# A change to a kernel

A Trainium2 kernel in raw Bass. Each change is traced through the code before it is run; then its result is given, and at the end why.

## The reference

~~~python
import numpy as np
import jax
import jax.numpy as jnp
def _softmax(x, axis=-1):
    return jax.nn.softmax(x, axis=axis)
def _gelu(x):
    return jax.nn.gelu(x, approximate=True)
def _silu(x):
    return jax.nn.silu(x)
def _sigmoid(x):
    return jax.nn.sigmoid(x)
def _layernorm(x, axis=-1, eps=1e-05):
    m = jnp.mean(x, axis=axis, keepdims=True)
    v = jnp.var(x, axis=axis, keepdims=True)
    return (x - m) / jnp.sqrt(v + eps)
def _scatter_add(tgt, idx, src, axis=0):
    return tgt.at[idx].add(src)
def _segment_sum(src, seg, n):
    return jax.ops.segment_sum(src, seg, n)
kernel_name = 'mk_gnn_resnorm_d2_gnn_r32_b1bfe8'
def setup_inputs(seed: int=0):
    np.random.seed(seed)
    _w = jnp.asarray
    def _rec_inputs():
        import jax
        import jax.numpy as jnp
        _gk = jax.random.key(seed)
        x = -0.0004402 + 1 * jax.random.normal(jax.random.fold_in(_gk, 1), (3125, 16), jnp.float32)
        src = jax.random.randint(jax.random.fold_in(_gk, 2), (100000,), 0, 3125, jnp.int32)
        dst = jnp.minimum((3125 * jax.random.uniform(jax.random.fold_in(_gk, 3), (100000,)) ** 2.0).astype(jnp.int32), 99999)
        _o = jnp.argsort(dst, stable=True)
        src = src[_o]
        dst = dst[_o]
        edge_attr_16 = -3.57403e-05 + 0.999761 * jax.random.normal(jax.random.fold_in(_gk, 12), (100000, 16), jnp.float32)
        return (x, src, dst, edge_attr_16)
    x, src, dst, edge_attr_16 = _rec_inputs()
    def _L0_gnn_setup():
        import jax, jax.numpy as jnp
        import numpy as np
        N_NODES = 30000
        N_EDGES = 9375
        IN_FEATS = 16
        OUT_FEATS = 16
        EDGE_DIM = 16
        key = jax.random.key(seed)
        ks = jax.random.split(key, 8)
        feat = jax.random.normal(ks[0], (N_NODES, IN_FEATS), dtype=jnp.float32)
        efeat = jax.random.normal(ks[1], (N_EDGES, EDGE_DIM), dtype=jnp.float32)
        W_msg = jax.random.normal(ks[2], (EDGE_DIM, IN_FEATS * OUT_FEATS), dtype=jnp.float32) * 0.1
        b_msg = jnp.zeros((IN_FEATS * OUT_FEATS,), dtype=jnp.float32)
        W_attn = jax.random.normal(ks[3], (EDGE_DIM, IN_FEATS * OUT_FEATS), dtype=jnp.float32) * 0.1
        b_attn = jnp.zeros((IN_FEATS * OUT_FEATS,), dtype=jnp.float32)
        src = jax.random.randint(ks[4], (N_EDGES,), 0, N_NODES, dtype=jnp.int32)
        dst = jax.random.randint(ks[5], (N_EDGES,), 0, N_NODES, dtype=jnp.int32)
        return {'feat': feat, 'efeat': efeat, 'W_msg': W_msg, 'b_msg': b_msg, 'W_attn': W_attn, 'b_attn': b_attn, 'src': src, 'dst': dst}
    _L0_gnn_all = _L0_gnn_setup()
    _L0_gnn_in = {k: v for k, v in _L0_gnn_all.items() if k in ('W_msg', 'b_msg', 'W_attn', 'b_attn')}
    del _L0_gnn_all
    def _L1_gnn_setup():
        import jax, jax.numpy as jnp
        import numpy as np
        N_NODES = 6250
        N_EDGES = 100000
        F_IN = 16
        N_CLASSES = 16
        def _gin_conv(x, src, dst, eps, wa, ba, wb, bb, n_nodes):
            agg = jax.ops.segment_sum(x[src], dst, num_segments=n_nodes)
            h = (1.0 + eps) * x + agg
            h = jax.nn.relu(h @ wa + ba) @ wb + bb
            return h
        key = jax.random.key(seed)
        ks = jax.random.split(key, 8)
        s = 1.0 / np.sqrt(F_IN)
        return {'x': jax.random.normal(ks[0], (N_NODES, F_IN), dtype=jnp.float32), 'edge_index': jax.random.randint(ks[1], (2, N_EDGES), 0, N_NODES, dtype=jnp.int32), 'eps1': jnp.zeros((), dtype=jnp.float32), 'w1a': jax.random.normal(ks[2], (F_IN, 16), dtype=jnp.float32) * s, 'b1a': jnp.zeros((16,), dtype=jnp.float32), 'w1b': jax.random.normal(ks[3], (16, 16), dtype=jnp.float32) * 0.25, 'b1b': jnp.zeros((16,), dtype=jnp.float32), 'eps2': jnp.zeros((), dtype=jnp.float32), 'w2a': jax.random.normal(ks[4], (16, N_CLASSES), dtype=jnp.float32) * 0.25, 'b2a': jnp.zeros((N_CLASSES,), dtype=jnp.float32), 'w2b': jax.random.normal(ks[5], (N_CLASSES, N_CLASSES), dtype=jnp.float32) * 0.25, 'b2b': jnp.zeros((N_CLASSES,), dtype=jnp.float32)}
    _L1_gnn_all = _L1_gnn_setup()
    _L1_gnn_in = {k: v for k, v in _L1_gnn_all.items() if k in ('eps1', 'w1a', 'b1a', 'w1b', 'b1b', 'eps2', 'w2a', 'b2a', 'w2b', 'b2b')}
    del _L1_gnn_all
    return {'x': x, 'src': src, 'dst': dst, 'edge_attr_16': edge_attr_16, 'L0_gnn_W_msg': _L0_gnn_in['W_msg'], 'L0_gnn_b_msg': _L0_gnn_in['b_msg'], 'L0_gnn_W_attn': _L0_gnn_in['W_attn'], 'L0_gnn_b_attn': _L0_gnn_in['b_attn'], 'L1_gnn_eps1': _L1_gnn_in['eps1'], 'L1_gnn_w1a': _L1_gnn_in['w1a'], 'L1_gnn_b1a': _L1_gnn_in['b1a'], 'L1_gnn_w1b': _L1_gnn_in['w1b'], 'L1_gnn_b1b': _L1_gnn_in['b1b'], 'L1_gnn_eps2': _L1_gnn_in['eps2'], 'L1_gnn_w2a': _L1_gnn_in['w2a'], 'L1_gnn_b2a': _L1_gnn_in['b2a'], 'L1_gnn_w2b': _L1_gnn_in['w2b'], 'L1_gnn_b2b': _L1_gnn_in['b2b']}
def reference(x, src, dst, edge_attr_16, L0_gnn_W_msg, L0_gnn_b_msg, L0_gnn_W_attn, L0_gnn_b_attn, L1_gnn_eps1, L1_gnn_w1a, L1_gnn_b1a, L1_gnn_w1b, L1_gnn_b1b, L1_gnn_eps2, L1_gnn_w2a, L1_gnn_b2a, L1_gnn_w2b, L1_gnn_b2b):
    import jax
    import jax.numpy as jnp
    def _L0_gnn_ref(feat, efeat, W_msg, b_msg, W_attn, b_attn, src, dst):
        import jax, jax.numpy as jnp
        import numpy as np
        N_NODES = 30000
        N_EDGES = 9375
        IN_FEATS = 16
        OUT_FEATS = 16
        EDGE_DIM = 16
        N, in_f = feat.shape
        E = efeat.shape[0]
        w_m = (efeat @ W_msg + b_msg).reshape(E, in_f, -1)
        w_a = (efeat @ W_attn + b_attn).reshape(E, in_f, -1)
        h_src = feat[src][:, :, None]
        e1 = w_m * h_src
        e2 = w_a * h_src
        seg_max = jax.ops.segment_max(e2, dst, num_segments=N)
        ex = jnp.exp(e2 - seg_max[dst])
        denom = jax.ops.segment_sum(ex, dst, num_segments=N)
        attn = ex / denom[dst]
        ft = jax.ops.segment_sum(e1 * attn, dst, num_segments=N)
        return ft.sum(axis=1)
    def _L1_gnn_ref(x, edge_index, eps1, w1a, b1a, w1b, b1b, eps2, w2a, b2a, w2b, b2b):
        import jax, jax.numpy as jnp
        import numpy as np
        N_NODES = 6250
        N_EDGES = 100000
        F_IN = 16
        N_CLASSES = 16
        def _gin_conv(x, src, dst, eps, wa, ba, wb, bb, n_nodes):
            agg = jax.ops.segment_sum(x[src], dst, num_segments=n_nodes)
            h = (1.0 + eps) * x + agg
            h = jax.nn.relu(h @ wa + ba) @ wb + bb
            return h
        src, dst = (edge_index[0], edge_index[1])
        n = x.shape[0]
        h = jax.nn.relu(_gin_conv(x, src, dst, eps1, w1a, b1a, w1b, b1b, n))
        h = _gin_conv(h, src, dst, eps2, w2a, b2a, w2b, b2b, n)
        return jax.nn.log_softmax(h, axis=1)
    edge_index = jnp.stack([src, dst])
    x = _layernorm(x + _L0_gnn_ref(x, edge_attr_16, L0_gnn_W_msg, L0_gnn_b_msg, L0_gnn_W_attn, L0_gnn_b_attn, src, dst), axis=-1)
    x = _layernorm(x + _L1_gnn_ref(x, edge_index, L1_gnn_eps1, L1_gnn_w1a, L1_gnn_b1a, L1_gnn_w1b, L1_gnn_b1b, L1_gnn_eps2, L1_gnn_w2a, L1_gnn_b2a, L1_gnn_w2b, L1_gnn_b2b), axis=-1)
    return x
_drawn_inputs = setup_inputs
def setup_inputs(seed=0):
    import zlib
    import numpy as np
    out = dict(_drawn_inputs(seed))
    spreads = {'L0_gnn_b_msg': (0.0, 0.1),
     'L0_gnn_b_attn': (0.0, 0.1),
     'L1_gnn_b1a': (0.0, 0.8),
     'L1_gnn_b1b': (0.0, 0.549),
     'L1_gnn_b2a': (0.0, 2.0),
     'L1_gnn_b2b': (0.0, 2.0)}
    factors = {}
    for name, (base, spread) in spreads.items():
        noise = np.random.default_rng([zlib.crc32(name.encode()), seed]).standard_normal(out[name].shape)
        drawn = base * np.exp(spread * noise) if base else spread * noise
        out[name] = jnp.asarray(drawn.astype(out[name].dtype))
    for name, factor in factors.items():
        out[name] = (out[name] * factor).astype(out[name].dtype)
    return out
~~~

## The kernel

This version passes the check below. Parts that the changes do not touch are left out, as marked.

~~~python
from contextlib import ExitStack
import concourse.bass as bass
from concourse import mybir
F32 = mybir.dt.float32
BF16 = mybir.dt.bfloat16
FP16 = mybir.dt.float16
I32 = mybir.dt.int32
ALU = mybir.AluOpType
ACT = mybir.ActivationFunctionType
AX = mybir.AxisListType
P = 128
N = 3125
E = 100000
F = 16
C = F * F
NT = -(-N // P)
NP = NT * P
G = 8
PAIRS = G // 2
GROUPS = (E + N * (G - 1)) // G
T = -(-GROUPS // (3 * P)) * 3
S = T * P
ROW = 100
KROWS = 100
SR = 256
SROWS = -(-E // SR)
STEPS = -(-(T + NT) // 4) * 4
WIN = 20
NW = NP // WIN
WG = 16
CW = WIN * NT
EU = 3
UNITS = -(-E // (EU * P))
RT = E // (EU * P) + NW
RC = -(-RT // P)
LOOPS = ((E // G) // (3 * P) + 1, T // 3)
JOINS = ((E // G // P + NT + 3) // 4, STEPS // 4)
CH = 3 * P
BIG = 1.0e30
FAR = 3.0e38
HBLK = G * P
NBLK = -(-E // HBLK)
HST = 5
HCH = 7
HPRE = 9
HSTEPS = 96
PREP = 8
PP = 125
PC = E // PP // PREP
EPS = 1e-5
EXACT = 256
BLOCKS = [(n0, min(512, NP - n0)) for n0 in range(0, NP, 512)]
NB = len(BLOCKS)
assert NBLK <= HSTEPS + 2 and HSTEPS <= 3 * LOOPS[0] and GROUPS <= S and PP * PC * PREP == E and NW % WG == 0 and NW * WIN == NP
def ge(eng, sema, value):
    if not isinstance(value, int) or value > 0:
        eng.wait_ge(sema, value)
def program(nc, x, src, dst, ef, w_msg, b_msg, w_att, b_att, gin, out):
    with ExitStack() as ctx:
        def sem(name):
            return ctx.enter_context(nc.semaphore(name))
        def sb(name, shape, dt, at=ctx):
            return at.enter_context(nc.sbuf_tensor(name, shape, dt))
        def dram(name, shape, dt):
            return nc.dram_tensor(name, shape, dt).ap()
        edge_rows = dram("edge_rows", (E + G, ROW), BF16)
        h_rows = dram("h_rows", (NBLK * HBLK, F), F32)
        dst_rows = dram("dst_rows", (SROWS + 1, SR), I32)
        src_rows = dram("src_rows", (SROWS + 1, SR), I32)
        start_row_d = dram("start_row_d", (NP + 8,), F32)
        g0_row_d = dram("g0_row_d", (NP,), F32)
        slot_row_d = dram("slot_row_d", (NP,), F32)
        group_table = dram("group_table", (S, 4), F32)
# ... lines 74 to 78 left out
        quad = ctx.enter_context(nc.psum_tensor("quad", [P, 4, 512], F32))
        bank = [quad[:, i, :] for i in range(4)] + [ctx.enter_context(nc.psum_tensor(f"bank{i}", [P, 512], F32)) for i in range(4, 8)]
# ... lines 81 to 95 left out
        h_stage = sb("h_stage", [P, HST, G, F], F32)
        setup = ExitStack()
        r_a = sb("r_a", [1, NP + 8], F32, setup)
        r_b = sb("r_b", [1, NP], F32, setup)
        r_c = sb("r_c", [1, NP], F32, setup)
        r_g = sb("r_g", [1, NP], F32, setup)
        r_i = sb("r_i", [1, NP], I32, setup)
        ef_in = sb("ef_in", [PP, 2, PC, F], F32, setup)
        resid = sb("resid", [PP, PC, F], F32, setup)
        rows = sb("rows", [PP, 2, PC, ROW], BF16, setup)
        node_id = sb("node_id", [P, NT], F32, setup)
        pads = sb("pads", [P, 512], F32, setup)
        pad_end = sb("pad_end", [1, 8], F32, setup)
        r_row = sb("r_row", [1, NW + 1], F32, setup)
        win_no = sb("win_no", [1, NW + 1], F32, setup)
        pads_i = sb("pads_i", [1, SR], I32, setup)
        found_r = sb("found_r", [P, NT], F32, setup)
        found_i = sb("found_i", [P, NT], I32, setup)
# ... lines 114 to 122 left out
        tables = ExitStack()
# ... lines 124 to 137 left out
        estf = sb("estf", [P, T], F32, tables)
        eslot = sb("eslot", [P, T, G], F32, tables)
        wf = sb("wf", [F + 1, F, 2, F], F32, tables)
        wh = sb("wh", [F + 1, 3, 2 * C], BF16, tables)
        wflag = sb("wflag", [1, F, 2, F], BF16, tables)
        kst = sb("kst", [1, STEPS], F32, tables)
        kcmp = sb("kcmp", [1, STEPS, NT], F32, tables)
        kwin = sb("kwin", [1, STEPS], F32, tables)
        tile_hot = sb("tile_hot", [T, STEPS], F32, tables)
        kt_i = sb("kt_i", [1, NT], I32, tables)
        kt_f = sb("kt_f", [1, NT], F32, tables)
        last_tile = sb("last_tile", [1, 1], F32, tables)
        past_win = sb("past_win", [P, RC, NW + 1], BF16, tables)
        iter_win = sb("iter_win", [P, RC], F32, tables)
        unit_f = sb("unit_f", [P, RC], F32, tables)
        unit_q = sb("unit_q", [P, RC, EU], F32, tables)
        unit_i = sb("unit_i", [P, RC, EU], I32, tables)
        er = sb("er", [P, 2, RC, EU * P], I32, tables)
        eh = sb("eh", [P, RC, EU * P], I32, tables)
        tables.close()
        setup.close()
        levels = ExitStack()
        mt = sb("mt", [P, 2, S], F32, levels)
        level1 = ExitStack()
        blk = sb("blk", [P, 3, G, ROW], BF16, level1)
        eft = sb("eft", [KROWS, 3, G, P], BF16, level1)
        hb = sb("hb", [P, 3, G, F], F32, level1)
        em = sb("em", [P, 3, G, F, 2, F], F32, level1)
        mx = sb("mx", [P, 2, F, F], F32, level1)
        spb = sb("spb", [P, 3, 3 * C], F32, level1)
        estc = sb("estc", [P, 3], I32, level1)
        est_i = sb("est_i", [P, T + 1], I32, level1)
        gate = sb("gate", [P, (T + 1) * G], BF16, level1)
# ... lines 171 to 247 left out
            "y_ready out_done zero_ready x_zero iters_bcast units_ready src_out left_made acc_zero tile_hot_ready step_owners left_ready "
            "left_or left_out left_past any_ready any_turned flag_ready zeros_out left_in left_ps left_kept "
            "sums_out extra_in agg_ready h_ready iotas_ready fetched").split()]
        ef_ld = [sem(f"ef_ld{i}") for i in range(2)]
        rows_out = [sem(f"rows_out{i}") for i in range(2)]
        blk_in = [sem(f"blk_in{i}") for i in range(3)]
        h_in = [sem(f"h_in{i}") for i in range(3)]
        spill_out = [sem(f"spill_out{i}") for i in range(3)]
        md_in = [sem(f"md_in{i}") for i in range(4)]
        src_ld = [sem(f"src_ld{i}") for i in range(2)]
        h_got = [sem(f"h_got{i}") for i in range(HST)]
        h_out = [sem(f"h_out{i}") for i in range(HST)]
        def blocks_by(t):
            return min(NBLK, HPRE + 89 * t // 96)
        def load_src(eng, c):
            n = min(HCH, E // HBLK - c * HCH)
            part = src[c * HCH * HBLK:(c * HCH + n) * HBLK].rearrange("(c p j) -> p c j", p=P, j=G)
            eng.dma_start(src_ring[:, c % 2, 0:n, :], part).then_inc(src_ld[c % 2], 16)
            if n < HCH:
                rest = E - (c * HCH + n) * HBLK
                eng.dma_start(src_ring[0:rest // G, c % 2, n, :], src[E - rest:E].rearrange("(p j) -> p j", j=G)).then_inc(src_ld[c % 2], 16)
        def scores(b, j, n):
            return em[:, b, j:j + n, :, 0, :].rearrange("p j i o -> p (j i) o")
        def messages(b, j, n):
            return em[:, b, j:j + n, :, 1, :].rearrange("p j i o -> p (j i) o")
        def loops(eng):
            return eng.value_load(counts[0:1, 0:1], min_val=LOOPS[0] - 3, max_val=LOOPS[1] - 3) + 3
        def joins(eng):
            return eng.value_load(counts[0:1, 1:2], min_val=JOINS[0] - 3, max_val=JOINS[1] - 3) + 3
        def dense_windows(eng):
            return eng.value_load(counts[0:1, 2:3], min_val=0, max_val=NW - 1) + 1
        def window_iters(engine, v):
            return nc.values_load_multi_w_load_instructions(win_iter[0:1, bass.ds(WG * v, WG + 1)], [engine], min_val=0,
                                                            max_val=RT)[1]
        block = ctx.enter_context(nc.Block())
        @block.sync
        def _(sp):
# ... lines 285 to 293 left out
            sp.dma_start(src_rows[0:SROWS - 1, :], src[0:(SROWS - 1) * SR].rearrange("(r c) -> r c", c=SR)).then_inc(src_out, 16)
            sp.dma_start(src_rows[SROWS - 1:SROWS, 0:last], src[(SROWS - 1) * SR:E].rearrange("(a c) -> a c", a=1)).then_inc(src_out, 16)
            sp.dma_start(src_rows[SROWS - 1:SROWS, last:SR], pads_i[0:1, 0:SR - last]).then_inc(src_out, 16)
            sp.dma_start(src_rows[SROWS:SROWS + 1, :], pads_i[0:1, :]).then_inc(src_out, 16)
            sp.dma_start(group_table.rearrange("(t p) k -> t (p k)", p=P), pads[0:T, 0:4 * P]).then_inc(x_out, 16)
            sp.dma_start(edge_rows[E:E + G, :].rearrange("(a e) r -> a (e r)", a=1),
                         pads[0:1, 0:G * ROW // 2].bitcast(BF16)).then_inc(x_out, 16)
            def keep_h(n):
                sp.wait_ge(h_got[n % HST], 16 * G * (n // HST + 1))
                sp.dma_start(h_rows[n * HBLK:(n + 1) * HBLK, :].rearrange("(p j) f -> p (j f)", p=P),
                             h_stage[:, n % HST, :, :].rearrange("p j f -> p (j f)")).then_inc(h_out[n % HST], 16)
                if n % HCH == HCH - 1 and n // HCH + 2 < NBLK // HCH:
                    load_src(sp, n // HCH + 2)
            sp.wait_ge(start_kept, 1)
            sp.dma_start(start_row_d[0:NP].rearrange("(t p) -> t p", p=P), start_t[:, :]).then_inc(start_out, 16)
            sp.dma_start(start_row_d[NP:NP + 8].rearrange("(a p) -> a p", a=1), pad_end[0:1, :]).then_inc(start_out, 16)
            sp.wait_ge(start_out, 32)
# ... lines 311 to 338 left out
            def spill(t, b):
                sp.wait_ge(sums_kept, t + 1)
                sp.dma_start(group_sums[bass.ds(t, 1)].rearrange("a p c -> p (a c)"), spb[:, b, :]).then_inc(spill_out[b], 16)
            for n in range(8, HPRE):
                keep_h(n)
# ... lines 344 to 358 left out
            def load(k, b):
                ge(sp, node_ps, k - 3)
                sp.nop(nofuse=True)
                tile = sp.value_load(step_tile[0:1, bass.ds(k, 1)], min_val=0, max_val=T - 1)
                sp.dma_start(md[:, b, :], group_sums[bass.ds(tile, 1)].rearrange("a p c -> p (a c)")).then_inc(md_in[b], 16)
# ... lines 364 to 411 left out
        def _(pool):
            done = [0]
            def link(ins):
                done[0] += 1
                ins.then_inc(pool_step, 1)
                pool.wait_ge(pool_step, done[0])
            def iota(t, pattern, channel=0):
                link(pool.iota(t, pattern, base=0, channel_multiplier=channel, allow_small_or_imprecise_dtypes=True))
# ... lines 420 to 435 left out
            def collect(n):
                k, c = n % HST, n // HCH
                if n % HCH == 0:
                    pool.wait_ge(src_ld[c % 2], 16 * (c // 2 + 1) if (c + 1) * HCH * HBLK <= E else 16 * (c // 2 + 2))
                ge(pool, h_out[k], 16 * (n // HST))
                for j in range(G):
                    pool.indirect_dma_start(h_stage[:, k, j, :], None, x,
                                            bass.IndirectOffsetOnAxis(ap=src_ring[:, c % 2, n % HCH, j:j + 1], axis=0)).then_inc(h_got[k], 16)
            pool.wait_ge(rows_found, 1)
            pool.wait_ge(pad_out, 64)
            for t in range(NT):
                pool.indirect_dma_start(srow[:, t, :], None, dst_rows,
                                        bass.IndirectOffsetOnAxis(ap=found_i[:, t:t + 1], axis=0)).then_inc(search_in, 16)
            for n in range(6):
                collect(n)
# ... lines 451 to 460 left out
            pool.wait_ge(scatter_ready, 1)
            pool.wait_ge(x_out, 32)
            for t in range(NT):
                pool.indirect_dma_start(group_table, bass.IndirectOffsetOnAxis(ap=slot_i[:, t:t + 1], axis=0),
# ... lines 465 to 467 left out
            for c in range(RC):
                for q in range(EU):
                    for k, ids in enumerate((src_rows, dst_rows)):
                        pool.indirect_dma_start(er[:, k, c, q * P:(q + 1) * P], None, ids.rearrange("r (h e) -> (r h) e", e=P),
                                                bass.IndirectOffsetOnAxis(ap=unit_i[:, c, q:q + 1], axis=0)).then_inc(er_in, 16)
            for n in range(6, HPRE):
                collect(n)
            pool.wait_ge(tables_ready, 1)
            base = done[0]
            def fetch(t, b, index, rows):
                ge(pool, rows_turned, t - 2)
                pool.nop(nofuse=True)
                pool.indirect_dma_start(blk[:, b, :, :].rearrange("p g r -> p (g r)"), None, edge_rows,
                                        bass.IndirectOffsetOnAxis(ap=index, axis=0)).then_inc(blk_in[b], 16)
                ge(pool, slot_scored, PAIRS * (t - 2))
                pool.nop(nofuse=True)
                pool.indirect_dma_start(hb[:, b, :, :].rearrange("p g f -> p (g f)"), None, h_rows[0:rows, :],
                                        bass.IndirectOffsetOnAxis(ap=index, axis=0)).then_inc(h_in[b], 16)
            def fetch_early(t):
                if t < NBLK:
                    pool.wait_ge(h_out[t % HST], 16 * (t // HST + 1))
                fetch(t, t % 3, est_i[:, t:t + 1], HBLK * (t + 1 if t < NBLK else NBLK))
            def fetch_late(t, b, i):
                pool.wait_ge(blk_in[b], 16 * i)
                pool.wait_ge(h_in[b], 16 * i)
                pool.nop(nofuse=True)
                pool.tensor_copy(estc[:, b:b + 1], est_i[:, bass.ds(t, 1)]).then_inc(pool_step, 1)
                pool.wait_ge(pool_step, base + t - HSTEPS)
                pool.nop(nofuse=True)
                fetch(t, b, estc[:, b:b + 1], HBLK * NBLK)
            fetch_early(0)
            for t in range(HSTEPS):
                fetch_early(t + 1)
                for n in range(blocks_by(t), blocks_by(t + 1)):
                    collect(n)
            n3 = loops(pool)
            n4 = joins(pool)
            pool.wait_ge(h_out[(NBLK - 1) % HST], 16 * ((NBLK - 1) // HST + 1))
            with pool.Fori(HSTEPS // 3, n3) as i:
                for b in range(3):
                    fetch_late(3 * i + b + 1, (b + 1) % 3, i if b < 2 else i + 1)
            pool.wait_ge(blk_in[0], 16 * n3 + 16)
            pool.wait_ge(h_in[0], 16 * n3 + 16)
            pool.nop(nofuse=True)
            pool.sem_inc(fetched, 1)
            pool.wait_ge(fence_in, 16)
            past = -(-(S + 1) * 2 // (8 * C)) + 1
            pool.memset(acc[:, past:NT + 1, :], 0.0).then_inc(acc_zero, 1)
            pool.wait_ge(scans_ready, 1)
            pool.memset(acc[:, 2:past, :], 0.0).then_inc(acc_zero, 1)
            pool.wait_ge(mc_done, 4 * n4)
            pool.nop(nofuse=True)
# ... lines 520 to 524 left out
        def _(pe):
# ... lines 526 to 537 left out
            pe.matmul(bank[6][:, 0:STEPS], ones_row[0:1, :], kwin[0:1, :], start=True, stop=True)
            pe.matmul(bank[6][:, STEPS:2 * STEPS], ones_row[0:1, :], kst[0:1, :], start=True, stop=True).then_inc(wk_bcast, 1)
            pe.wait_ge(carry_ready, 1)
            pe.transpose(bank[3][0:4, 0:T], carry[:, :], identf[0:T, 0:T]).then_inc(carry_turned, 1)
# ... lines 542 to 547 left out
            pe.wait_ge(tile_hot_ready, 1)
            pe.matmul(bank[6][:, 2 * STEPS:3 * STEPS], gs[:, 0, :], tile_hot[:, :], start=True, stop=True).then_inc(step_owners, 1)
            pe.wait_ge(er_ready, 1)
            for k in range(2):
# ... lines 552 to 558 left out
            def turn(t, b):
                pe.wait_ge(flag_done, t + 1)
                ge(pe, eft_done, t)
                for j in range(G):
                    mm = pe.transpose(turned[0:KROWS, j * P:(j + 1) * P], blk[:, b, j, 0:KROWS], identb[:, :])
                mm.then_inc(rows_turned, 1)
            def message(t, b, j):
                if j == 0:
                    pe.wait_ge(eft_done, t + 1)
                if j % 2 == 0:
                    ge(pe, slot_scored, PAIRS * t + j // 2 - 1)
                mm = pe.matmul(bank[j % 4][:, :], eft[:, b, j, :], wst[:, :], start=True, stop=True)
                if j % 2 == 1:
                    mm.then_inc(slot_product, 1)
            def total(t, b, j):
                if j == 0:
                    ge(pe, sums_kept, t)
                if j % 4 == 0:
                    pe.wait_ge(weighed, 2 * t + j // 4 + 1)
                mm = pe.matmul(bank[5][:, :], identf[:, :], em[:, b, j, :, :, :].rearrange("p i a o -> p (i a o)"),
                               start=(j == 0), stop=(j == G - 1))
                if j == G - 1:
                    mm.then_inc(sum_done, 1)
            def turn_max(t, b):
                pe.wait_ge(max_taken, 4 * t + 4)
                ge(pe, max_kept, t)
                for h in range(2):
                    mm = pe.transpose(bank[6][:, h * P:(h + 1) * P], spb[:, b, h * P:(h + 1) * P], identf[:, :])
                mm.then_inc(max_turned, 1)
            def step(t, b, before=3, left=3):
                def totals(*slots):
                    for j in slots:
                        if before >= 2:
                            total(t - 2, (b + 1) % 3, j)
                totals(0, 1, 2)
                if before >= 1:
                    turn_max(t - 1, (b + 2) % 3)
                totals(3)
                for j in (4, 5):
                    message(t, b, j)
                totals(4)
                for j in (6, 7):
                    message(t, b, j)
                totals(5)
                if left >= 2:
                    turn(t + 2, (b + 2) % 3)
                totals(6)
                for j in range(4):
                    if left >= 1:
                        message(t + 1, (b + 1) % 3, j)
                totals(7)
# ... lines 610 to 626 left out
            def turn_back(k, b):
                pe.wait_ge(mc_done, k + 1)
                ge(pe, sub_done, k - 3)
                for h in range(2):
                    mm = pe.transpose(bank[b][:, h * P:(h + 1) * P], mc[:, b, h, :], identf[:, :])
                mm.then_inc(node_max_turned, 1)
            def to_nodes(k, b):
                pe.wait_ge(wmul_done, k + 1)
                ge(pe, node_add, k - 3)
                pe.matmul(bank[4 + b][:, :], own_hot[:, b, :], md[:, b, C:3 * C], start=True, stop=True).then_inc(node_ps, 1)
            def join(k, b, more=True):
                if more:
                    turn_back(k + 2, (b + 2) % 4)
                to_nodes(k, b)
# ... lines 641 to 670 left out
            def left_products(c):
                with pe.If(some == 1):
                    hw = dense_windows(pe)
                    with pe.Fori(0, hw) as w:
                        pe.wait_ge(left_made, hw * c + w + 1)
                        for h in range(NT):
                            mm = pe.matmul(bank[6][0:3 * F, 0:WIN], xs[:, h, :, :].rearrange("p a f -> p (a f)"),
                                           left[:, :].rearrange("p (n h) -> p h n", h=NT)[:, h, :], start=(h == 0), stop=(h == NT - 1))
                        mm.then_inc(left_ps, 1)
            pe.wait_ge(win_ev, NW)
            pe.wait_ge(gin_in, 16 * 16)
            def neighbours(c, q):
                k, (n0, n) = c * NB + q, BLOCKS[q]
                ge(pe, xt_ev, k - 1)
                for t in range(n0 // P, (n0 + n) // P):
                    mm = pe.transpose(bank[k % 2][0:F, t * P - n0:t * P - n0 + P], (x1, hn)[c][:, t, :], identf[:, :])
                mm.then_inc(xt_ps, 1)
                ge(pe, conv_ev, k - 1)
                for h in range(NT):
                    mm = pe.matmul(bank[2 + k % 2][0:3 * F, 0:n], xs[:, h, :, :].rearrange("p a f -> p (a f)"), cnt[:, h, n0:n0 + n],
                                   start=(h == 0), stop=(h == NT - 1))
                mm.then_inc(conv_ps, 1)
            def map_first(c, q):
                k, (n0, n) = c * NB + q, BLOCKS[q]
                pe.wait_ge(conv_ev, k + 1)
                pe.wait_ge(agg_ready, k + 1)
                pe.wait_ge(xt_ev, k + 1)
                ge(pe, hid_ev, k - 1)
                pe.matmul(bank[4 + k % 2][0:F, 0:n], gw[:, c, :], agg[:, k % 2, 0:n], start=True, stop=False)
                pe.matmul(bank[4 + k % 2][0:F, 0:n], gwe[:, c, :], xt[:, k % 2, 0:n], start=False, stop=True).then_inc(hid_ps, 1)
            def map_second(c, q):
                k, (n0, n) = c * NB + q, BLOCKS[q]
                pe.wait_ge(hid_ev, k + 1)
                for t in range(n0 // P, (n0 + n) // P):
                    mm = pe.matmul(bank[7][:, t * F:(t + 1) * F], ut[:, k % 2, t * P - n0:(t + 1) * P - n0], gb[:, c, :],
                                   start=True, stop=True)
                mm.then_inc(map2, 1)
# ... lines 708 to 713 left out
                    if q >= 2:
                        map_second(c, q - 2)
                    if 1 <= q <= NB:
                        map_first(c, q - 1)
        @block.scalar
        def _(act):
            ef_v = ef.rearrange("(p c e) f -> p c (e f)", p=PP, c=PREP)
            rows_v = edge_rows[0:E, :].rearrange("(p c e) r -> p c (e r)", p=PP, c=PREP)
            for c in range(2):
                load_src(act, c)
            for c in range(2):
                act.dma_start(ef_in[:, c, :, :].rearrange("p e f -> p (e f)"), ef_v[:, c]).then_inc(ef_ld[c], 16)
            act.wait_ge(pre_fill, 2)
            def raise_rows(c):
                b = c % 2
                act.wait_ge(ef_ld[b], 16 * (c // 2 + 1))
                ge(act, rows_out[b], 16 * (c // 2))
                act.activation(rows[:, b, :, 0:3 * F].rearrange("p e (k f) -> p e k f", k=3),
                               ef_in[:, b, :, :].unsqueeze(2).to_broadcast([PP, PC, 3, F]), ACT.Copy).then_inc(rows_high, 1)
                act.wait_ge(rows_resid, c + 1)
                act.activation(rows[:, b, :, 3 * F:5 * F].rearrange("p e (k f) -> p e k f", k=2),
                               resid[:, :, :].unsqueeze(2).to_broadcast([PP, PC, 2, F]), ACT.Copy).then_inc(rows_mid, 1)
                if c + 2 < PREP:
                    act.wait_ge(rows_high, c + 1)
                    act.dma_start(ef_in[:, b, :, :].rearrange("p e f -> p (e f)"), ef_v[:, c + 2]).then_inc(ef_ld[b], 16)
                act.wait_ge(rows_done, c + 1)
                act.dma_start(rows_v[:, c], rows[:, b, :, :].rearrange("p e r -> p (e r)")).then_inc(rows_out[b], 16)
            for c in range(5):
                raise_rows(c)
            act.wait_ge(fill_ready, 3)
            act.dma_start(wf[0:F, :, 0, :], w_att.rearrange("k (i o) -> k i o", i=F)).then_inc(w_in, 16)
            act.dma_start(wf[0:F, :, 1, :], w_msg.rearrange("k (i o) -> k i o", i=F)).then_inc(w_in, 16)
            act.dma_start(wf[F:F + 1, :, 0, :], b_att.rearrange("(a i o) -> a i o", a=1, i=F)).then_inc(w_in, 16)
# ... lines 747 to 756 left out
            def flags(t, b, i):
                act.wait_ge(blk_in[b], 16 * (i + 1))
                act.nop(nofuse=True)
                act.activation(blk[:, b, :, KROWS - 1], gate[:, bass.ds(t * G, G)], ACT.Relu).then_inc(flag_done, 1)
            def keep_turned(t, b):
                act.wait_ge(rows_turned, t + 1)
                ge(act, slot_product, PAIRS * (t - 2))
                act.activation(eft[:, b, :, :].rearrange("p g e -> p (g e)"), turned[0:KROWS, :], ACT.Copy).then_inc(eft_done, 1)
            def exps(t, b):
                for q in range(2):
                    act.wait_ge(shifted, 2 * t + q + 1)
                    act.activation(scores(b, 4 * q, 4), scores(b, 4 * q, 4), ACT.Exp).then_inc(exp_done, 1)
            def keep_max(t, b):
                act.wait_ge(max_turned, t + 1)
                act.nop(nofuse=True)
                act.activation(mt[:, :, bass.ds(t * P, P)], bank[6][:, 0:2 * P].rearrange("p (h g) -> p h g", h=2),
                               ACT.Copy).then_inc(max_kept, 1)
            def keep_sums(t, b, i):
                act.wait_ge(sum_done, t + 1)
                ge(act, spill_out[b], 16 * i)
                act.activation(spb[:, b, C:3 * C], bank[5][:, :], ACT.Copy).then_inc(sums_kept, 1)
            def step(t, b, i, before=3, left=3):
                if left >= 2:
                    keep_turned(t + 2, (b + 2) % 3)
                if before >= 1:
                    keep_max(t - 1, (b + 2) % 3)
                if before >= 2:
                    keep_sums(t - 2, (b + 1) % 3, i - 1 if b < 2 else i)
                exps(t, b)
                if left >= 3:
                    flags(t + 3, b, i + 1)
# ... lines 788 to 804 left out
            def maxima(k, b):
                ge(act, node_max_turned, k - 3)
                act.nop(nofuse=True)
                tile = act.value_load(step_tile[0:1, bass.ds(k, 1)], min_val=0, max_val=T - 1)
                act.nop(nofuse=True)
                act.activation(mc[:, b, :, :], mt[:, :, bass.ds(tile * P, P)], ACT.Copy).then_inc(mc_done, 1)
            def factors(k, b):
                act.wait_ge(sub_done, k + 1)
                act.activation(md[:, b, 0:C], md[:, b, 0:C], ACT.Exp).then_inc(wexp_done, 1)
# ... lines 814 to 867 left out
        def _(dve):
            done = [0]
            def link(ins):
                done[0] += 1
                ins.then_inc(dve_step, 1)
                dve.wait_ge(dve_step, done[0])
            dve.wait_ge(const_ready, 4)
            dve.wait_ge(in_last, 16)
            dve.tensor_copy(rl_f[:, 0:SROWS], rl_i[:, :]).then_inc(last_ready, 1)
            dve.wait_ge(last_bcast, 1)
            link(dve.tensor_copy(rl_b[:, :], bank[0][:, 0:SROWS]))
            link(dve.tensor_tensor(less[:, :, :], rl_b[:, :].unsqueeze(1).to_broadcast([P, NT, SROWS]),
                                   node_id[:, :].unsqueeze(2).to_broadcast([P, NT, SROWS]), ALU.is_lt))
# ... lines 881 to 885 left out
            def split_rows(c):
                b = c % 2
                dve.wait_ge(rows_high, c + 1)
                ge(dve, rows_mid, c)
                ge(dve, rows_done, c)
                dve.tensor_tensor(resid[:, :, :], ef_in[:, b, :, :], rows[:, b, :, 0:F], ALU.subtract).then_inc(rows_resid, 1)
                dve.wait_ge(rows_mid, c + 1)
                dve.tensor_tensor(rows[:, b, :, 5 * F:6 * F], resid[:, :, :], rows[:, b, :, 3 * F:4 * F],
                                  ALU.subtract).then_inc(rows_done, 1)
# ... lines 895 to 1024 left out
            for c in range(2):
                dve.wait_ge(rows_out[c], 16 * PREP // 2)
            dve.sem_inc(tables_ready, 1)
            n3 = loops(dve)
            n4 = joins(dve)
            with dve.Fori(n3, T // 3 + 1) as i:
                for h in range(2):
                    dve.tensor_scalar(mt[:, h, bass.ds((i - 1) * CH, CH)], w500[:, 0:1].to_broadcast([P, CH]), 0.0, -BIG,
                                      ALU.mult, ALU.add)
            def score(t, b, q):
                dve.wait_ge(slot_product, PAIRS * t + q + 1)
                dve.tensor_tensor(em[:, b, 2 * q:2 * q + 2, :, :, :].rearrange("p j i a o -> p (j i) (a o)"),
                                  quad[:, 2 * q % 4:2 * q % 4 + 2, :].rearrange("p j (i c) -> p (j i) c", i=F),
                                  hb[:, b, 2 * q:2 * q + 2, :].rearrange("p j i -> p (j i)").unsqueeze(2).to_broadcast([P, 2 * F, 2 * F]),
                                  ALU.mult).then_inc(slot_scored, 1)
            def weigh(t, b, q):
                dve.wait_ge(exp_done, 2 * t + q + 1)
                dve.tensor_tensor(messages(b, 4 * q, 4), messages(b, 4 * q, 4), scores(b, 4 * q, 4), ALU.mult).then_inc(weighed, 1)
            def raise_empty(t, b, i):
                dve.wait_ge(h_in[b], 16 * (i + 1))
                dve.nop(nofuse=True)
                dve.tensor_tensor(hb[:, b, :, :], hb[:, b, :, :],
                                  gate[:, bass.ds(t * G, G)].unsqueeze(2).to_broadcast([P, G, F]), ALU.max).then_inc(h_ready, 1)
            def step(t, b, i, before=3):
                dve.wait_ge(h_ready, t + 1)
                ge(dve, sum_done, t - 2)
                for q in range(3):
                    score(t, b, q)
                halves = mx[:, :, :, :].rearrange("p j i o -> p (j i) o")
                dve.wait_ge(slot_scored, PAIRS * t + 2)
                dve.tensor_tensor(halves, scores(b, 0, 2), scores(b, 2, 2), ALU.max).then_inc(max_taken, 1)
                score(t, b, 3)
                for q in range(2):
                    if q == 1 and before >= 1:
                        weigh(t - 1, (b + 2) % 3, 0)
                    dve.wait_ge(slot_scored, PAIRS * t + 3 + q)
                    dve.wait_ge(max_taken, 4 * t + q + 1)
                    dve.tensor_tensor(halves, halves, scores(b, 4 + 2 * q, 2), ALU.max).then_inc(max_taken, 1)
                if before >= 1:
                    weigh(t - 1, (b + 2) % 3, 1)
                dve.wait_ge(max_taken, 4 * t + 3)
                ge(dve, max_turned, t - 2)
                ge(dve, spill_out[b], 16 * i)
                dve.tensor_tensor(spb[:, b, 0:C].rearrange("p (i o) -> p i o", i=F), mx[:, 0, :, :], mx[:, 1, :, :],
                                  ALU.max).then_inc(max_taken, 1)
                raise_empty(t + 1, (b + 1) % 3, i if b < 2 else i + 1)
                dve.wait_ge(max_taken, 4 * t + 4)
                for q in range(2):
                    slots = em[:, b, 4 * q:4 * q + 4, :, 0, :]
                    dve.tensor_tensor(slots, slots, spb[:, b, 0:C].rearrange("p (i o) -> p i o", i=F).unsqueeze(1)
                                      .to_broadcast([P, 4, F, F]), ALU.subtract).then_inc(shifted, 1)
            raise_empty(0, 0, 0)
            for t in range(3):
# ... lines 1078 to 1083 left out
            dve.wait_ge(fence_in, 16)
            dve.wait_ge(max_kept, 3 * n3)
            for h in range(2):
                dve.tensor_tensor_scan(mt[:, h, 0:CH], fence[:, 0:CH], mt[:, h, 0:CH], 0.0, ALU.add, ALU.max).then_inc(scan_done, 1)
# ... lines 1088 to 1101 left out
            def tile_factors(k, b, i):
                ge(dve, node_ps, k - 3)
                dve.nop(nofuse=True)
                dve.tensor_scalar(own_hot[:, b, :], iotaf[:, :], step_own[:, bass.ds(k, 1)], None,
                                  ALU.is_equal).then_inc(own_done, 1)
                dve.wait_ge(md_in[b], 16 * (i + 1))
                dve.wait_ge(node_max_turned, k + 1)
                dve.tensor_tensor(md[:, b, 0:C], md[:, b, 0:C], bank[b][:, 0:C], ALU.subtract).then_inc(sub_done, 1)
            def scale(k, b):
                dve.wait_ge(wexp_done, k + 1)
                dve.wait_ge(own_done, k + 1)
                sums = md[:, b, C:3 * C].rearrange("p (i a o) -> p i a o", i=F, a=2)
                dve.tensor_tensor(sums, sums, md[:, b, 0:C].rearrange("p (i o) -> p i o", i=F).unsqueeze(2)
                                  .to_broadcast([P, F, 2, F]), ALU.mult).then_inc(wmul_done, 1)
            def add_nodes(k, b):
                if isinstance(k, int) and k == 0:
                    dve.wait_ge(acc_zero, 3)
                win = dve.value_load(step_win[0:1, bass.ds(k, 1)], min_val=0, max_val=NT)
                dve.wait_ge(node_ps, k + 1)
                ge(dve, node_add, k)
                dve.nop(nofuse=True)
                node = acc[:, bass.ds(win, 1), :].rearrange("p a c -> p (a c)")
                dve.tensor_tensor(node, node, bank[4 + b][:, :], ALU.add).then_inc(node_add, 1)
            def join(k, b, i):
                tile_factors(k, b, i)
                if not isinstance(k, int) or k >= 1:
                    scale(k - 1, (b + 3) % 4)
                if not isinstance(k, int) or k >= 2:
                    add_nodes(k - 2, (b + 2) % 4)
# ... lines 1131 to 1156 left out
            def layernorm(result, v, square, n, ready):
                link(dve.tensor_reduce(st1[:, :], v[:, :, :], AX.X, ALU.add))
                link(dve.tensor_scalar(st1[:, :], st1[:, :], 1.0 / F, None, ALU.mult))
                link(dve.tensor_tensor(v[:, :, :], v[:, :, :], st1[:, :].unsqueeze(2).to_broadcast([P, NT, F]), ALU.subtract))
                link(dve.tensor_tensor(square[:, :, :], v[:, :, :], v[:, :, :], ALU.mult))
                link(dve.tensor_reduce(st1[:, :], square[:, :, :], AX.X, ALU.add))
                link(dve.tensor_scalar(st1[:, :], st1[:, :], 1.0 / F, EPS, ALU.mult, ALU.add))
                dve.sem_inc(ln_var, 1)
                dve.wait_ge(ln_sd, n)
                link(dve.reciprocal(st2[:, :], st2[:, :]))
                link(dve.tensor_tensor(result[:, :, :], v[:, :, :], st2[:, :].unsqueeze(2).to_broadcast([P, NT, F]), ALU.mult))
                dve.sem_inc(ready, 1)
# ... lines 1169 to 1240 left out
def kernel(**inputs):
# ... lines 1242 to 1246 left out
    for name, value in inputs.items():
# ... lines 1248 to 1251 left out
        a[name] = nc.dram_tensor(f"in_{name}", v.shape, mybir.dt.from_np(v.dtype), kind="ExternalInput").ap()
    out = nc.dram_tensor("out_0", (N, F), F32, kind="ExternalOutput").ap()
# ... lines 1254 to 1259 left out
~~~

## The check

Each version is built for the chip and then run in the instruction-level simulator with its race detector on. The run must end, and the outputs must be finite and agree with the reference within bounds. A version can fail by a data race, a semaphore race, a deadlock, NaN or inf, wrong values, a read of memory that it has not written, or a refusal by the build. The simulator fills memory that was never written with NaN and refuses most reads of bytes that still belong to an earlier tile. The race detector takes semaphore waits and drains, with what follows from them, as order. Queue order serves between TensorE's matmuls and transposes, except in the row-tile case below; on another engine it does not order a compute instruction's write after an earlier compute instruction's read, whatever the distance. It also counts as data races, when nothing orders them, two engines on one PSUM bank and 32-partition quadrant, reads included; two matmuls from different row tiles of one tiling mode into one bank and quadrant; and two Pool instructions in which different Q7 cores both read or both write the same 16 partitions, the cores being counted from each operand's start partition. A wait on an engine's compute instruction covers its earlier compute instructions. Most reads of SBUF or PSUM bytes last written under another tensor's name are refused, padding included.

## Change 1, to the kernel above

~~~diff
--- before.py
+++ after.py
@@ -20,7 +20,9 @@
 GROUPS = (E + N * (G - 1)) // G
 T = -(-GROUPS // (3 * P)) * 3
 S = T * P
-ROW = 100
+ROW = 132
+H0 = 100
+WORDS = ROW // 2
 KROWS = 100
 SR = 256
 SROWS = -(-E // SR)
@@ -63,8 +65,7 @@
             return at.enter_context(nc.sbuf_tensor(name, shape, dt))
         def dram(name, shape, dt):
             return nc.dram_tensor(name, shape, dt).ap()
-        edge_rows = dram("edge_rows", (E + G, ROW), BF16)
-        h_rows = dram("h_rows", (NBLK * HBLK, F), F32)
+        edge_rows = dram("edge_rows", (E + G, WORDS), F32)
         dst_rows = dram("dst_rows", (SROWS + 1, SR), I32)
         src_rows = dram("src_rows", (SROWS + 1, SR), I32)
         start_row_d = dram("start_row_d", (NP + 8,), F32)
@@ -102,9 +103,10 @@
         r_i = sb("r_i", [1, NP], I32, setup)
         ef_in = sb("ef_in", [PP, 2, PC, F], F32, setup)
         resid = sb("resid", [PP, PC, F], F32, setup)
-        rows = sb("rows", [PP, 2, PC, ROW], BF16, setup)
+        rows_f = sb("rows_f", [PP, 2, PC, WORDS], F32, setup)
+        rows = rows_f[:, :, :, :].bitcast(BF16)
         node_id = sb("node_id", [P, NT], F32, setup)
-        pads = sb("pads", [P, 512], F32, setup)
+        pads = sb("pads", [P, G * WORDS], F32, setup)
         pad_end = sb("pad_end", [1, 8], F32, setup)
         r_row = sb("r_row", [1, NW + 1], F32, setup)
         win_no = sb("win_no", [1, NW + 1], F32, setup)
@@ -141,7 +143,6 @@
         wh = sb("wh", [F + 1, 3, 2 * C], BF16, tables)
         wflag = sb("wflag", [1, F, 2, F], BF16, tables)
         kst = sb("kst", [1, STEPS], F32, tables)
-        kcmp = sb("kcmp", [1, STEPS, NT], F32, tables)
         kwin = sb("kwin", [1, STEPS], F32, tables)
         tile_hot = sb("tile_hot", [T, STEPS], F32, tables)
         kt_i = sb("kt_i", [1, NT], I32, tables)
@@ -153,15 +154,18 @@
         unit_q = sb("unit_q", [P, RC, EU], F32, tables)
         unit_i = sb("unit_i", [P, RC, EU], I32, tables)
         er = sb("er", [P, 2, RC, EU * P], I32, tables)
+        compare = ExitStack()
+        kcmp = sb("kcmp", [1, STEPS, NT], F32, compare)
+        compare.close()
         eh = sb("eh", [P, RC, EU * P], I32, tables)
         tables.close()
         setup.close()
         levels = ExitStack()
         mt = sb("mt", [P, 2, S], F32, levels)
         level1 = ExitStack()
-        blk = sb("blk", [P, 3, G, ROW], BF16, level1)
+        blk_f = sb("blk_f", [P, 3, G, WORDS], F32, level1)
+        blk = blk_f[:, :, :, :].bitcast(BF16)
         eft = sb("eft", [KROWS, 3, G, P], BF16, level1)
-        hb = sb("hb", [P, 3, G, F], F32, level1)
         em = sb("em", [P, 3, G, F, 2, F], F32, level1)
         mx = sb("mx", [P, 2, F, F], F32, level1)
         spb = sb("spb", [P, 3, 3 * C], F32, level1)
@@ -251,7 +255,6 @@
         ef_ld = [sem(f"ef_ld{i}") for i in range(2)]
         rows_out = [sem(f"rows_out{i}") for i in range(2)]
         blk_in = [sem(f"blk_in{i}") for i in range(3)]
-        h_in = [sem(f"h_in{i}") for i in range(3)]
         spill_out = [sem(f"spill_out{i}") for i in range(3)]
         md_in = [sem(f"md_in{i}") for i in range(4)]
         src_ld = [sem(f"src_ld{i}") for i in range(2)]
@@ -266,6 +269,8 @@
             if n < HCH:
                 rest = E - (c * HCH + n) * HBLK
                 eng.dma_start(src_ring[0:rest // G, c % 2, n, :], src[E - rest:E].rearrange("(p j) -> p j", j=G)).then_inc(src_ld[c % 2], 16)
+        def sources(b, j, n):
+            return blk_f[:, b, j:j + n, H0 // 2:WORDS]
         def scores(b, j, n):
             return em[:, b, j:j + n, :, 0, :].rearrange("p j i o -> p (j i) o")
         def messages(b, j, n):
@@ -297,11 +302,15 @@
             sp.dma_start(src_rows[SROWS:SROWS + 1, :], pads_i[0:1, :]).then_inc(src_out, 16)
             sp.dma_start(group_table.rearrange("(t p) k -> t (p k)", p=P), pads[0:T, 0:4 * P]).then_inc(x_out, 16)
             sp.dma_start(edge_rows[E:E + G, :].rearrange("(a e) r -> a (e r)", a=1),
-                         pads[0:1, 0:G * ROW // 2].bitcast(BF16)).then_inc(x_out, 16)
+                         pads[0:1, 0:G * WORDS]).then_inc(x_out, 16)
             def keep_h(n):
                 sp.wait_ge(h_got[n % HST], 16 * G * (n // HST + 1))
-                sp.dma_start(h_rows[n * HBLK:(n + 1) * HBLK, :].rearrange("(p j) f -> p (j f)", p=P),
-                             h_stage[:, n % HST, :, :].rearrange("p j f -> p (j f)")).then_inc(h_out[n % HST], 16)
+                first, past = n * HBLK, min((n + 1) * HBLK, E)
+                for c in range(first * PREP // E, (past - 1) * PREP // E + 1):
+                    sp.wait_ge(rows_out[c % 2], 16 * (c // 2 + 1))
+                with nc.allow_non_contiguous_dma(reason="the 16 numbers of a source at the end of each edge's row"):
+                    sp.dma_start(edge_rows[first:past, H0 // 2:WORDS].rearrange("(p j) f -> p j f", j=G),
+                                 h_stage[0:(past - first) // G, n % HST, :, :]).then_inc(h_out[n % HST], 16)
                 if n % HCH == HCH - 1 and n // HCH + 2 < NBLK // HCH:
                     load_src(sp, n // HCH + 2)
             sp.wait_ge(start_kept, 1)
@@ -474,27 +483,23 @@
                 collect(n)
             pool.wait_ge(tables_ready, 1)
             base = done[0]
-            def fetch(t, b, index, rows):
+            def fetch(t, b, index, past):
                 ge(pool, rows_turned, t - 2)
-                pool.nop(nofuse=True)
-                pool.indirect_dma_start(blk[:, b, :, :].rearrange("p g r -> p (g r)"), None, edge_rows,
-                                        bass.IndirectOffsetOnAxis(ap=index, axis=0)).then_inc(blk_in[b], 16)
                 ge(pool, slot_scored, PAIRS * (t - 2))
                 pool.nop(nofuse=True)
-                pool.indirect_dma_start(hb[:, b, :, :].rearrange("p g f -> p (g f)"), None, h_rows[0:rows, :],
-                                        bass.IndirectOffsetOnAxis(ap=index, axis=0)).then_inc(h_in[b], 16)
+                pool.indirect_dma_start(blk_f[:, b, :, :].rearrange("p g r -> p (g r)"), None, edge_rows[0:past, :],
+                                        bass.IndirectOffsetOnAxis(ap=index, axis=0)).then_inc(blk_in[b], 16)
             def fetch_early(t):
                 if t < NBLK:
                     pool.wait_ge(h_out[t % HST], 16 * (t // HST + 1))
-                fetch(t, t % 3, est_i[:, t:t + 1], HBLK * (t + 1 if t < NBLK else NBLK))
+                fetch(t, t % 3, est_i[:, t:t + 1], HBLK * (t + 1) if t < NBLK - 1 else E + G)
             def fetch_late(t, b, i):
                 pool.wait_ge(blk_in[b], 16 * i)
-                pool.wait_ge(h_in[b], 16 * i)
                 pool.nop(nofuse=True)
                 pool.tensor_copy(estc[:, b:b + 1], est_i[:, bass.ds(t, 1)]).then_inc(pool_step, 1)
                 pool.wait_ge(pool_step, base + t - HSTEPS)
                 pool.nop(nofuse=True)
-                fetch(t, b, estc[:, b:b + 1], HBLK * NBLK)
+                fetch(t, b, estc[:, b:b + 1], E + G)
             fetch_early(0)
             for t in range(HSTEPS):
                 fetch_early(t + 1)
@@ -507,7 +512,6 @@
                 for b in range(3):
                     fetch_late(3 * i + b + 1, (b + 1) % 3, i if b < 2 else i + 1)
             pool.wait_ge(blk_in[0], 16 * n3 + 16)
-            pool.wait_ge(h_in[0], 16 * n3 + 16)
             pool.nop(nofuse=True)
             pool.sem_inc(fetched, 1)
             pool.wait_ge(fence_in, 16)
@@ -717,13 +721,13 @@
                         map_first(c, q - 1)
         @block.scalar
         def _(act):
-            ef_v = ef.rearrange("(p c e) f -> p c (e f)", p=PP, c=PREP)
-            rows_v = edge_rows[0:E, :].rearrange("(p c e) r -> p c (e r)", p=PP, c=PREP)
+            ef_v = ef.rearrange("(c p e) f -> p c (e f)", p=PP, c=PREP)
+            rows_v = edge_rows[0:E, :].rearrange("(c p e) r -> p c (e r)", p=PP, c=PREP)
             for c in range(2):
                 load_src(act, c)
             for c in range(2):
                 act.dma_start(ef_in[:, c, :, :].rearrange("p e f -> p (e f)"), ef_v[:, c]).then_inc(ef_ld[c], 16)
-            act.wait_ge(pre_fill, 2)
+            act.wait_ge(pre_fill, 3)
             def raise_rows(c):
                 b = c % 2
                 act.wait_ge(ef_ld[b], 16 * (c // 2 + 1))
@@ -737,7 +741,7 @@
                     act.wait_ge(rows_high, c + 1)
                     act.dma_start(ef_in[:, b, :, :].rearrange("p e f -> p (e f)"), ef_v[:, c + 2]).then_inc(ef_ld[b], 16)
                 act.wait_ge(rows_done, c + 1)
-                act.dma_start(rows_v[:, c], rows[:, b, :, :].rearrange("p e r -> p (e r)")).then_inc(rows_out[b], 16)
+                act.dma_start(rows_v[:, c], rows_f[:, b, :, :].rearrange("p e r -> p (e r)")).then_inc(rows_out[b], 16)
             for c in range(5):
                 raise_rows(c)
             act.wait_ge(fill_ready, 3)
@@ -871,6 +875,7 @@
                 done[0] += 1
                 ins.then_inc(dve_step, 1)
                 dve.wait_ge(dve_step, done[0])
+            dve.memset(rows_f[:, :, :, H0 // 2:WORDS], 0.0).then_inc(pre_fill, 1)
             dve.wait_ge(const_ready, 4)
             dve.wait_ge(in_last, 16)
             dve.tensor_copy(rl_f[:, 0:SROWS], rl_i[:, :]).then_inc(last_ready, 1)
@@ -1033,17 +1038,17 @@
                                       ALU.mult, ALU.add)
             def score(t, b, q):
                 dve.wait_ge(slot_product, PAIRS * t + q + 1)
-                dve.tensor_tensor(em[:, b, 2 * q:2 * q + 2, :, :, :].rearrange("p j i a o -> p (j i) (a o)"),
-                                  quad[:, 2 * q % 4:2 * q % 4 + 2, :].rearrange("p j (i c) -> p (j i) c", i=F),
-                                  hb[:, b, 2 * q:2 * q + 2, :].rearrange("p j i -> p (j i)").unsqueeze(2).to_broadcast([P, 2 * F, 2 * F]),
+                dve.tensor_tensor(em[:, b, 2 * q:2 * q + 2, :, :, :].rearrange("p j i a o -> p j i (a o)"),
+                                  quad[:, 2 * q % 4:2 * q % 4 + 2, :].rearrange("p j (i c) -> p j i c", i=F),
+                                  sources(b, 2 * q, 2).unsqueeze(3).to_broadcast([P, 2, F, 2 * F]),
                                   ALU.mult).then_inc(slot_scored, 1)
             def weigh(t, b, q):
                 dve.wait_ge(exp_done, 2 * t + q + 1)
                 dve.tensor_tensor(messages(b, 4 * q, 4), messages(b, 4 * q, 4), scores(b, 4 * q, 4), ALU.mult).then_inc(weighed, 1)
             def raise_empty(t, b, i):
-                dve.wait_ge(h_in[b], 16 * (i + 1))
+                dve.wait_ge(blk_in[b], 16 * (i + 1))
                 dve.nop(nofuse=True)
-                dve.tensor_tensor(hb[:, b, :, :], hb[:, b, :, :],
+                dve.tensor_tensor(sources(b, 0, G), sources(b, 0, G),
                                   gate[:, bass.ds(t * G, G)].unsqueeze(2).to_broadcast([P, G, F]), ALU.max).then_inc(h_ready, 1)
             def step(t, b, i, before=3):
                 dve.wait_ge(h_ready, t + 1)
~~~

### Trace

1. The hunks in order.
- Constants: `ROW` 132, `H0` 100, `WORDS` 66.
- DRAM: `edge_rows` becomes F32 `(E + G, 66)`; `h_rows` goes.
- SBUF setup: `rows` becomes a BF16 view of `rows_f`; `pads` grows to 528 words.
- SBUF tables: `kcmp` moves to a scope closed before `eh`, so the two share bytes.
- SBUF level 1: `blk` is a view of `blk_f`; `hb` goes.
- Semaphores: `h_in` goes. `sources` is new.
- `keep_h` writes words 50 to 65 of `edge_rows` and waits on `rows_out`.
- `fetch` makes one gather behind two waits.
- `ef_v`, `rows_v` go from `(p c e)` to `(c p e)`; `pre_fill` goes from 2 to 3, with a new DVE memset.
- `score` and `raise_empty` use `sources` and `blk_in`.

2. Row layout. A row is 264 bytes. BF16 columns 0 to 99 are bytes 0 to 199; `H0 // 2` = 50, so the h words are bytes 200 to 263, which is 16 floats. Column `KROWS - 1` = 99 is bytes 198 and 199. Flags and the transposes of `0:KROWS` therefore touch no byte of `sources`, and the 4-byte alignment holds.

3. Do the unwritten tail words reach DRAM as NaN? `dve.memset(rows_f[:, :, :, H0 // 2:WORDS], 0.0).then_inc(pre_fill, 1)` is the first DVE instruction, and ACT waits `pre_fill, 3` before its first row. Two older increments plus this one make 3, so the wait needs all of them. The older fills of columns 96 to 99 are left out. Were one written up to `ROW`, it would meet this memset unordered; the printed lines do not show it. The fill of `pads` is also left out.

4. Does a chunk DMA overwrite h? Chunk c now covers edges 12500c to 12500c+12499, `rows_v[:, c]` being [125, 6600] against `rows_f` [125, 6600]. In `keep_h(n)` the chunks run from first·8//100000 to (past−1)·8//100000.
- n=0: chunk 0, `rows_out[0]` ≥ 16.
- n=12: rows 12288 to 13311, chunks 0 and 1, both ≥ 16.
- n=97: rows 99328 to 99999, chunk 7, `rows_out[1]` ≥ 64; 672/8 = 84 partitions.

Can chunk 2 meet chunk 0's threshold? The Trainium skill's DMA page warns that two DMAs in flight on one semaphore can blur a threshold. `ge(act, rows_out[b], 16 * (c // 2))` holds the second until the first is complete, so each value names one DMA.

5. Does SP's new wait hang? Blocks 0 to 8 end at edge 9215, so they need chunk 0 only. That chunk needs ACT, `pre_fill`, `ef_ld` and DVE's `split_rows(0)`. `collect(5)` waits `h_out[0]`, hence chunk 0. Whether `split_rows(0)` sits behind work that SP does after `keep_h(0)` is left out. Blocks past 12 come when chunks 1 to 7 have no visible dependency on them; `tables_ready` waits for all eight chunks.

6. Gather bounds. For tile t the largest full start is 8(128t+127), plus 8 rows = 1024(t+1), the `past` used. The smallest group count is 12500, reached in tile 97, so a padding start of E could first occur there, and `t < NBLK - 1` sends 97 to E+G = 100008. `fetch_early` ends at t=96, having waited every `h_out` up to block 96. Before the late loop Pool waits `h_out[2]` ≥ 320, which is block 97. The pad rows come from `pads`, under `x_out` 32. Nothing unwritten among the h words is gathered.

7. Buffer reuse. `fetch(t)` waits `rows_turned` t−2 and `slot_scored` 4(t−2), so tile t−3 is turned and scored. For t=3 these are 1 and 4; for t=50, 48 and 192; for t=3·n3, both counts name the tile three before. Flags on t−3 precede its turn; `raise_empty` on t−3 precedes its score through `h_ready`. All users of the slot are covered, and `blk_in[b]` cannot take a later increment while `raise_empty` or `flags` of this tile is waiting.

8. Does holding the BF16 part back until scoring close a cycle? ACT's `flags(t + 3)` now needs all scores of t. Those need PE `message(t, 4..7)`, whose predecessors in PE `step(t)` are totals of t−2 and `turn_max(t-1)`. Their `weighed` counts come from DVE step t−1, and the exps from ACT step t−2. `score(t, 3)` comes before `weigh(t-1, 0)` on DVE. ACT's `exps(t)` already needed the same scores just before the flags. PE `turn(t + 2)` needs scores of t−1, whose products were issued in step t−1. First trips: fetches 0 to 2 need no wait. There is no cycle.

9. Operands. `score` has em [P,2,16,32], quad [P,2,16,32] and sources with steps 66, 1, 0: three free dimensions. The Trainium skill gives `tensor_tensor` three 3-D patterns, and `scale` already has i, a broadcast a, and o. One input is PSUM, one SBUF. `raise_empty` uses [P,8,16]. The store of [128,8,16] moves 64-byte runs, well under the descriptor limit. All are legal.

10. Space. `rows_f` adds 12800 bytes, `pads` 64. `eh` (6144) now lies under `kcmp` (14800), so the tables peak grows 6720. Level 1 changes by +1536 −1536 = 0. The full total has left-out terms, so no sum can be closed.

11. Shared bytes of `kcmp` and `eh`. The writer of `eh` is left out. PE consumes `kwin` before `er_ready`, which suits `kcmp` dying first, but the exact order stays unseen. Moved setup bytes: `pads` now lies under `em`, not `blk`. DVE's first `em` write follows `slot_product`, `eft_done`, `rows_turned`, `flag_done`, `blk_in` and Pool's `x_out` wait, so it is ordered. `rows_f` under `blk_f` and `eft` is closed by `tables_ready`.

12. Removed waits. Each printed `h_in` wait has gone or become `blk_in`; the tail `blk_in[0]` ≥ 16·n3+16 covers the last gather.

13. Weighing. No printed line gives a fault. The riskiest new access is the h store into `edge_rows` beside the chunk DMAs, closed by `sp.wait_ge(rows_out[c % 2], 16 * (c // 2 + 1))`. What remains open is unseen: the old fills of `rows` and `pads`, whether `split_rows(0)` sits behind work that SP does after `keep_h(0)`, the order of `kcmp` and `eh`, and the space total. A pass is forecast; a data race is the next likeliest.

Verdict before the run: it passes the check (chance of passing: 77 in 100).

### Result

The version passed the check. It also gave the right result on a Trainium2 chip.

## Why change 1 passed

A near version produced NaN or inf:

~~~text
NonfiniteError: h_stage has 56 nan elements, 0.1708984375%
~~~

From that version to this one (the hunks that bear on the fault; 4 others are left out):

~~~diff
--- before.py
+++ after.py
@@ -65,5 +66,5 @@
         def dram(name, shape, dt):
             return nc.dram_tensor(name, shape, dt).ap()
-        edge_rows = dram("edge_rows", (E + G, ROW), BF16)
+        edge_rows = dram("edge_rows", (E + G, WORDS), F32)
         dst_rows = dram("dst_rows", (SROWS + 1, SR), I32)
         src_rows = dram("src_rows", (SROWS + 1, SR), I32)
@@ -103,7 +104,8 @@
         ef_in = sb("ef_in", [PP, 2, PC, F], F32, setup)
         resid = sb("resid", [PP, PC, F], F32, setup)
-        rows = sb("rows", [PP, 2, PC, ROW], BF16, setup)
+        rows_f = sb("rows_f", [PP, 2, PC, WORDS], F32, setup)
+        rows = rows_f[:, :, :, :].bitcast(BF16)
         node_id = sb("node_id", [P, NT], F32, setup)
-        pads = sb("pads", [P, G * ROW // 2], F32, setup)
+        pads = sb("pads", [P, G * WORDS], F32, setup)
         pad_end = sb("pad_end", [1, 8], F32, setup)
         r_row = sb("r_row", [1, NW + 1], F32, setup)
@@ -162,5 +164,6 @@
         mt = sb("mt", [P, 2, S], F32, levels)
         level1 = ExitStack()
-        blk = sb("blk", [P, 3, G, ROW], BF16, level1)
+        blk_f = sb("blk_f", [P, 3, G, WORDS], F32, level1)
+        blk = blk_f[:, :, :, :].bitcast(BF16)
         eft = sb("eft", [KROWS, 3, G, P], BF16, level1)
         em = sb("em", [P, 3, G, F, 2, F], F32, level1)
@@ -307,6 +310,6 @@
                     sp.wait_ge(rows_out[c % 2], 16 * (c // 2 + 1))
                 with nc.allow_non_contiguous_dma(reason="the 16 numbers of a source at the end of each edge's row"):
-                    sp.dma_start(edge_rows[first:past, H0:ROW].rearrange("(p j) f -> p j f", j=G),
-                                 h_stage[0:(past - first) // G, n % HST, :, :].bitcast(BF16)).then_inc(h_out[n % HST], 16)
+                    sp.dma_start(edge_rows[first:past, H0 // 2:WORDS].rearrange("(p j) f -> p j f", j=G),
+                                 h_stage[0:(past - first) // G, n % HST, :, :]).then_inc(h_out[n % HST], 16)
                 if n % HCH == HCH - 1 and n // HCH + 2 < NBLK // HCH:
                     load_src(sp, n // HCH + 2)
@@ -485,5 +488,5 @@
                 ge(pool, slot_scored, PAIRS * (t - 2))
                 pool.nop(nofuse=True)
-                pool.indirect_dma_start(blk[:, b, :, :].rearrange("p g r -> p (g r)"), None, edge_rows[0:past, :],
+                pool.indirect_dma_start(blk_f[:, b, :, :].rearrange("p g r -> p (g r)"), None, edge_rows[0:past, :],
                                         bass.IndirectOffsetOnAxis(ap=index, axis=0)).then_inc(blk_in[b], 16)
             def fetch_early(t):
@@ -739,5 +742,5 @@
                     act.dma_start(ef_in[:, b, :, :].rearrange("p e f -> p (e f)"), ef_v[:, c + 2]).then_inc(ef_ld[b], 16)
                 act.wait_ge(rows_done, c + 1)
-                act.dma_start(rows_v[:, c], rows[:, b, :, :].rearrange("p e r -> p (e r)")).then_inc(rows_out[b], 16)
+                act.dma_start(rows_v[:, c], rows_f[:, b, :, :].rearrange("p e r -> p (e r)")).then_inc(rows_out[b], 16)
             for c in range(5):
                 raise_rows(c)
~~~

The place that could break is the type under which the source features travel. The near version stored them with `h_stage[...].bitcast(BF16)` into a BF16 `edge_rows`. A float32 then counts as two BF16 numbers, and its low half is arbitrary mantissa bits. The message's figures fit this: 56 of 0.1708984375% is 32768 elements, one block of 128 × 8 × 16 floats seen as halves. Of its 16384 low halves, about 1 in 256, or 64, should have all exponent bits set. The bytes were sound; the simulator's finite check, applied under the BF16 view, refused them. That this reading happened at the store in `keep_h` is likely, since the message names only the tensor.

The passing version has `edge_rows` as F32 and stores `h_stage[0:(past - first) // G, n % HST, :, :]` unchanged, and gathers into `blk_f`. The opposite view is harmless: a finite BF16 pair read as one float32 takes its exponent from the finite high half, so the `rows_f` store stays finite.

The rule comes from the message. The near version on the chip: not run.

The trace in hindsight. The forecast was right, but no step tests the data type of the moves; step 2 checks only byte ranges and alignment. Step 4 decides the ordering correctly.

Step 6, "`t < NBLK - 1` sends 97 to E+G", is false: `fetch_early` stops at 96 and `NBLK - 1` is 97, so tile 97 gets `E + G` from `fetch_late`. Step 8, "fetches 0 to 2 need no wait", is false: each waits `h_out`. Also there, products of t−1 "issued in step t-1" holds for slots 4 to 7; slots 0 to 3 come in step t−2.

Steps 3, 5, 10 and 11 rest on left-out lines. The pass settles their doubts, for the simulator's check, about the old fills, SP's wait, space and the `kcmp`/`eh` order.

To carry over. When a change packs float32 values into rows of BF16, check the element type under which each DMA moves them: float32 bits seen as BF16 can read as NaN, while finite BF16 pairs seen as float32 cannot.
